# A change to a kernel

A Trainium2 kernel in Tile for eight cores. Each change is traced through the code before it is run; then its result is given, and at the end why.

## The inputs

From the reference program:

~~~python
kernel_name = 'mk_adj_ffn_d1_adj_256_b60fc5'
~~~

The reference program's inputs, by name, type and shape, before any split over the cores:

~~~text
x: bfloat16 [4096, 256]
adj: bfloat16 [4096, 4096]
L0_gnn_neigh_W: bfloat16 [256, 256]
L0_gnn_lin_W: bfloat16 [256, 512]
L0_ffn_ln1_w: bfloat16 [256]
L0_ffn_ln2_w: bfloat16 [256]
L0_ffn_wq: bfloat16 [256, 256]
L0_ffn_wk: bfloat16 [128, 256]
L0_ffn_wv: bfloat16 [128, 256]
L0_ffn_wo: bfloat16 [256, 256]
L0_ffn_router_w: bfloat16 [8, 256]
L0_ffn_w1: bfloat16 [8, 682, 256]
L0_ffn_w2: bfloat16 [8, 256, 682]
L0_ffn_w3: bfloat16 [8, 682, 256]
~~~

## The kernel

This version passes the check below. Parts that the changes do not touch are left out, as marked.

~~~python
import numpy as np
import ml_dtypes
import concourse.bass as bass
import concourse.tile as tile
from concourse import mybir
BF = mybir.dt.bfloat16
F32 = mybir.dt.float32
ACTF = mybir.ActivationFunctionType
ALU = mybir.AluOpType
AX = mybir.AxisListType
N = 4096
C = 256
L = 512
NT = 32
NE = 8
HID = 682
NH6 = 6
HSZ = [128, 128, 128, 128, 128, 42]
HP = 768
W1O = 0
W3O = 2 * HP
W2O = 4 * HP
WSZ = 4 * HP + NH6 * C
CAP = 192
NW = 12
GROUPS = [list(range(8))]
def input_shard_spec():
    ax = ("core_a", "core_b", "hbm")
    return {
        "L0_ffn_w1": (ax, None, None),
        "L0_ffn_w2": (ax, None, None),
        "L0_ffn_w3": (ax, None, None),
    }
def _tables():
# ... lines 35 to 38 left out
    r = np.arange(8)
    pos = (8 * l[None, :] + r[:, None]).astype(np.float32)
    ang = pos[:, None, :] * f[None, :, None]
    cs = np.concatenate([np.cos(ang), np.cos(ang)], axis=1)
    sn = np.concatenate([np.sin(ang), np.sin(ang)], axis=1)
    tab = np.concatenate([cs, sn], axis=2)
    m = np.zeros((8, 128, 16), np.float32)
    for pid in range(8):
        for rk in range(8):
            for a in range(16):
                for q in range(16):
                    m[pid, rk * 16 + a, q] = 1.0 if (a < q or (a == q and rk <= pid)) else 0.0
    cst = np.zeros((128, 456), np.float32)
    for k in range(128):
        cst[k, k + 1:128] = 1.0
    cst[:, 128:320] = np.arange(1, 193)
    cst[:, 320:328] = np.arange(8)
    cst[:, 328:456] = np.eye(128)
    b = ml_dtypes.bfloat16
    return tab.astype(b), m.astype(b), cst.astype(b)
def kernel(tc, ins, outs):
    nc = tc.nc
# ... lines 61 to 67 left out
    ET = mybir.EngineType
    ENG = {ET.PE, ET.Activation, ET.DVE, ET.Pool, ET.SP}
    from contextlib import ExitStack
    es = ExitStack()
    with es:
        const = es.enter_context(tc.sbuf_pool(name="const", bufs=1))
        keep = es.enter_context(tc.sbuf_pool(name="keep", bufs=1))
        ones_bf = const.tile([128, 1], BF, name="ones_bf")
        mhalf = const.tile([128, 8], F32, name="mhalf")
        mask01 = const.tile([128, 16], BF, name="mask01")
        rope = const.tile([128, 2 * L], BF, name="rope")
        cst = const.tile([128, 456], BF, name="cst")
        ident = cst[:, 328:456]
        ones128 = const.tile([128, 128], BF, name="ones128")
        ln1c = const.tile([128, 2], F32, name="ln1c")
        ln2c = const.tile([128, 2], F32, name="ln2c")
        ln1b = const.tile([128, 2], BF, name="ln1b")
        ln2b = const.tile([128, 2], BF, name="ln2b")
        vaug = keep.tile([128, NT, 2, 66], BF, name="vaug")
        pdiag = keep.tile([128, 4, 2, 2, 2, 128], BF, name="pdiag")
        flag = keep.tile([128, 1], mybir.dt.int32, name="flag")
        wpack = keep.tile([128, WSZ], BF, name="wpack")
        kT = keep.tile([128, 16, NT], BF, name="kT")
        vT = keep.tile([128, 16, NT], BF, name="vT")
        kall = keep.tile([128, 128, NT], BF, name="kall")
        vall = keep.tile([128, 128, NT], BF, name="vall")
        qT = keep.tile([128, 2, L], BF, name="qT")
        x1 = keep.tile([128, 4, C], F32, name="x1")
        ures = keep.tile([128, 4, C], F32, name="ures")
        MT = keep.tile([128, 2, C], BF, name="MT")
        L1T = keep.tile([128, 2, C], BF, name="L1T")
        wqT = keep.tile([128, 2, 2, 2, 64], BF, name="wqT")
        wqrT = keep.tile([128, 2, 2, 2, 64], BF, name="wqrT")
        wkT = keep.tile([128, 2, 2, 64], BF, name="wkT")
        wkrT = keep.tile([128, 2, 2, 64], BF, name="wkrT")
        wvT = keep.tile([128, 2, 128], BF, name="wvT")
        woT = keep.tile([128, 2, C], BF, name="woT")
        rtT = keep.tile([128, 2, NE], BF, name="rtT")
        def rsqrt_(outt, var, eps, w):
            t = small.tile([128, w], F32, name="rs_t", bufs=3)
            nc.vector.tensor_scalar(out=t[:], in0=var, scalar1=eps, scalar2=None, op0=ALU.add)
            nc.gpsimd.tensor_tensor(out=outt, in0=t[:], in1=mhalf[:, 0:w], op=ALU.pow)
        pa = ExitStack()
        with pa:
# ... lines 112 to 116 left out
            xs = big.tile([128, NT, C], BF, name="xs")
            rsx = big.tile([128, NT], F32, name="rsx")
            msx = big.tile([128, NT, 4], BF, name="msx")
            csb = big.tile([128, C], F32, name="csb")
            adjn = [big.tile([128, 4, 512], BF, name=f"adjn{g}") for g in range(8)]
            w1n = big.tile([128, NH6, C], BF, name="w1n")
            w3n = big.tile([128, NH6, C], BF, name="w3n")
            w2n = big.tile([128, 2, HID], BF, name="w2n")
            nWn = big.tile([128, 2, C], BF, name="nWn")
            linn = big.tile([128, 2, 2 * C], BF, name="linn")
            wqn = big.tile([128, 2, C], BF, name="wqn")
            wkn = big.tile([128, C], BF, name="wkn")
            wvn = big.tile([128, C], BF, name="wvn")
            won = big.tile([128, 2, C], BF, name="won")
            rtn = big.tile([8, C], BF, name="rtn")
            xm = big.tile([128, 4, C], BF, name="xm")
            fm = big.tile([128, 4, C], BF, name="fm")
            fmT = big.tile([128, 2, L], BF, name="fmT")
            xz = big.tile([128, 4, C], F32, name="xz")
            aggT = big.tile([128, 2, L], BF, name="aggT")
            rdeg = big.tile([128, 4], F32, name="rdeg")
            l2T = big.tile([128, 2, C], BF, name="l2T")
            h_bf = big.tile([128, 4, C], BF, name="h_bf")
            hT = big.tile([128, 2, L], BF, name="hT")
# ... lines 141 to 147 left out
            def load_x(g, e):
                e.dma_start(out=xs[:, 4 * g:4 * g + 4, :], in_=x_r[:, 4 * g:4 * g + 4, :])
            load_x(0, nc.scalar)
            nc.scalar.dma_start(out=cst[:], in_=cst_d[:, :])
            load_x(1, nc.scalar)
            for g in range(8):
# ... lines 154 to 185 left out
            def ln_group(src, dst, g):
                st = small.tile([128, 4, 6], F32, name="st")
                mv = small.tile([128, 4, 2], F32, name="mv")
                rs = small.tile([128, 4], F32, name="rs")
                nm = small.tile([128, 4], F32, name="nm")
# ... lines 191 to 194 left out
                rsqrt_(rs[:], mv[:, :, 1], 1e-5, 4)
                nc.vector.scalar_tensor_tensor(out=nm[:], in0=mv[:, :, 0], scalar=-1.0, in1=rs[:], op0=ALU.mult, op1=ALU.mult)
                for k in range(4):
                    nc.scalar.activation(out=dst[:, 4 * g + k, :], in_=src[:, 4 * g + k, :], func=ACTF.Identity,
                                         bias=nm[:, k:k + 1], scale=rs[:, k:k + 1])
            stx = big.tile([128, NT, 6], F32, name="stx")
            mvx = big.tile([128, NT, 2], F32, name="mvx")
            def stat(t):
# ... lines 203 to 209 left out
                P = nc.gpsimd
                ve = small.tile([128, 4], F32, name="ve")
                sd = small.tile([128, 4], F32, name="sd")
                P.tensor_scalar(out=ve[:], in0=mvx[:, ts, 1], scalar1=1e-5, scalar2=None, op0=ALU.add)
                P.tensor_tensor(out=rsx[:, ts], in0=ve[:], in1=mhalf[:, 0:4], op=ALU.pow)
                P.tensor_tensor(out=sd[:], in0=ve[:], in1=rsx[:, ts], op=ALU.mult)
                P.tensor_copy(out=msx[:, ts, 0], in_=mvx[:, ts, 0])
                P.tensor_tensor(out=msx[:, ts, 1], in0=mvx[:, ts, 0], in1=msx[:, ts, 0], op=ALU.subtract)
                P.tensor_copy(out=msx[:, ts, 2], in_=sd[:])
                P.tensor_tensor(out=msx[:, ts, 3], in0=sd[:], in1=msx[:, ts, 2], op=ALU.subtract)
            agg_ps = [psA.tile([128, 512], F32, name=f"agg{c}") for c in range(2)]
            deg_ps = psA.tile([128, 4, 4], F32, name="deg")
            def ptile():
                return psA.tile([128, 1024], BF, name="tp", bufs=3)
            def trans_multi(items, dst, eng, scale=None, view=None):
                tp = ptile()
                m_max, end = 0, 0
# ... lines 227 to 230 left out
                src = tp[:m_max, 0:end]
                if view is not None:
                    src = view(src)
                if scale is not None:
                    nc.scalar.activation(out=dst, in_=src, func=ACTF.Copy, scale=scale)
                elif eng == "v":
                    nc.vector.tensor_copy(out=dst, in_=src)
                else:
                    nc.scalar.copy(out=dst, in_=src)
            ats = {}
            def adj_T(t):
                tp = ptile()
                for j in range(4):
                    nc.tensor.transpose(tp[:, 128 * j:128 * (j + 1)], adjn[t // 4][:, j, 128 * (t % 4):128 * (t % 4 + 1)], ident)
                at = work.tile([128, 512], BF, name="at", bufs=6)
                if t % 2 == 0:
                    nc.vector.tensor_scalar(out=at[:], in0=tp[:, 0:512], scalar1=rsx[:, t:t + 1], scalar2=None, op0=ALU.mult)
                else:
                    nc.scalar.activation(out=at[:], in_=tp[:, 0:512], func=ACTF.Copy, scale=rsx[:, t:t + 1])
                ats[t] = at
            def adj_mm(t):
                at = ats.pop(t)
                for c in range(2):
                    nc.tensor.matmul(agg_ps[c][:], lhsT=xs[:, t, 128 * c:128 * (c + 1)], rhs=at[:],
                                     start=(t == 0), stop=(t == NT - 1))
                for j in range(4):
                    nc.tensor.matmul(deg_ps[:, j, :], lhsT=at[:, 128 * j:128 * (j + 1)], rhs=msx[:, t, :],
                                     start=(t == 0 and j == 0), stop=(t == NT - 1), skip_group_check=True)
            def safety():
                mp = psA.tile([128, 512], F32, name="mp", bufs=2)
                mats = [lambda cc, h=h: wqT[:, cc, h % 2, h // 2, :] for h in range(4)]
                mats += [lambda cc, g=g: wkT[:, cc, g, :] for g in range(2)]
                for n, f in enumerate(mats):
                    for cc in range(2):
                        nc.tensor.matmul(mp[0:64, 64 * n:64 * n + 64], lhsT=f(cc), rhs=f(cc), start=(cc == 0), stop=(cc == 1))
                gr = work.tile([64, 6, 64], F32, name="gr", bufs=1)
                gs = small.tile([64, 6], F32, name="gs", bufs=1)
                gm = small.tile([128, 8], F32, name="gm", bufs=1)
                of = small.tile([64, 128], F32, name="of", bufs=1)
                nc.vector.memset(of[:], 1.0)
                nc.vector.tensor_copy(out=gr[:].rearrange("p a b -> p (a b)"), in_=mp[0:64, 0:384])
                nc.vector.tensor_tensor(out=gr[:], in0=gr[:], in1=gr[:], op=ALU.mult)
                nc.vector.reduce_sum(out=gs[:], in_=gr[:], axis=AX.X)
                return of, gs, gm
            def safety2(of, gs, gm):
                mp = psA.tile([128, 512], F32, name="mp", bufs=2)
                nc.tensor.matmul(mp[:, 0:6], lhsT=of[:], rhs=gs[:], start=True, stop=True)
                nc.vector.tensor_copy(out=gm[:, 0:6], in_=mp[:, 0:6])
                nc.vector.tensor_tensor(out=gm[:, 0:4].rearrange("p (g i) -> p g i", g=2),
                                        in0=gm[:, 0:4].rearrange("p (g i) -> p g i", g=2),
                                        in1=gm[:, 4:6].unsqueeze(2).to_broadcast([128, 2, 2]), op=ALU.mult)
                nc.vector.reduce_max(out=gm[:, 6:7], in_=gm[:, 0:4], axis=AX.X)
                nc.vector.tensor_scalar(out=gm[:, 7:8], in0=gm[:, 6:7], scalar1=(60.0 * 8.0 / C) ** 4, scalar2=None, op0=ALU.is_le)
                nc.vector.tensor_copy(out=flag[:], in_=gm[:, 7:8])
            sv_ = []
            def side(t):
                if t == 30:
                    safety2(*sv_[0])
                if t == 6:
                    ln_group(xm, fm, 0)
                if t == 10:
                    nc.gpsimd.memset(wpack[:, W2O:], 0.0)
                    for o in range(4):
                        nc.gpsimd.memset(wpack[:, o * HP + HID:(o + 1) * HP], 0.0)
                if t == 18:
                    nc.gpsimd.memset(pdiag[:], 0.0)
                if t == 22:
                    nc.gpsimd.memset(vaug[:, :, :, 64:65], 1.0)
                if t == 13:
                    for cc in range(2):
                        trans_multi([(fm[:, j, 128 * cc:128 * (cc + 1)], 128 * j, 128, 128) for j in range(4)], fmT[:, cc, :], "s")
                if t == 11:
                    for cc in range(2):
                        trans_multi([(linn[:, o, 128 * cc:128 * (cc + 1)], 128 * o, 128, 128) for o in range(2)], L1T[:, cc, :], "s")
                if t == 12:
                    for hc in range(2):
                        trans_multi([(linn[:, o, 256 + 128 * hc:256 + 128 * (hc + 1)], 128 * o, 128, 128) for o in range(2)], l2T[:, hc, :], "s")
                if t in (18, 19):
                    for j in ((0, 1) if t == 18 else (2, 3)):
                        mp = psA.tile([128, 512], F32, name="mp", bufs=2)
                        for cc in range(2):
                            nc.tensor.matmul(mp[:, 0:C], lhsT=fmT[:, cc, 128 * j:128 * (j + 1)], rhs=L1T[:, cc, :],
                                             start=(cc == 0), stop=(cc == 1))
                        nc.vector.tensor_tensor(out=xz[:, j, :], in0=xm[:, j, :], in1=mp[:, 0:C], op=ALU.add)
                if t == 16:
                    for cc in range(2):
                        mp = psA.tile([128, 512], F32, name="mp", bufs=2)
# ... lines 318 to 321 left out
                if t == 17:
                    mp = psA.tile([128, 512], F32, name="mp", bufs=2)
# ... lines 324 to 343 left out
                if t == 27:
# ... lines 345 to 349 left out
                    for s, d in ((wq4, wqr4), (wk4, wkr4)):
                        nc.vector.tensor_scalar(out=d[:, :, 0:32], in0=s[:, :, 32:64], scalar1=-1.0, scalar2=None, op0=ALU.mult)
                        nc.vector.tensor_copy(out=d[:, :, 32:64], in_=s[:, :, 0:32])
            LAG = 3
# ... lines 354 to 369 left out
            dg = small.tile([128, 4], F32, name="dg")
            crr = small.tile([128, 4], F32, name="crr")
            dgs = small.tile([128, 4, 4], F32, name="dgs")
            nc.vector.tensor_copy(out=dgs[:], in_=deg_ps[:])
            nc.vector.scalar_tensor_tensor(out=dg[:], in0=dgs[:, :, 2], scalar=1.0, in1=dgs[:, :, 3], op0=ALU.add, op1=ALU.add)
            nc.vector.reciprocal(rdeg[:], dg[:])
            nc.vector.tensor_tensor(out=crr[:], in0=dgs[:, :, 0], in1=dgs[:, :, 1], op=ALU.add)
            nc.vector.scalar_tensor_tensor(out=crr[:], in0=crr[:], scalar=-1.0, in1=rdeg[:], op0=ALU.mult, op1=ALU.mult)
            for j in range(4):
                nc.vector.scalar_tensor_tensor(out=xz[:, j, :], in0=csb[:], scalar=crr[:, j:j + 1], in1=xz[:, j, :],
                                               op0=ALU.mult, op1=ALU.add)
            st = small.tile([128, 4, 6], F32, name="st")
            mv = small.tile([128, 4, 2], F32, name="mv")
            rs = small.tile([128, 4], F32, name="rs")
            hs = small.tile([128, 4], F32, name="hs")
            hv = small.tile([128, 4], F32, name="hv")
            for j in range(4):
                mp = psA.tile([128, 512], F32, name="mp", bufs=2)
# ... lines 388 to 390 left out
                nc.vector.scalar_tensor_tensor(out=x1[:, j, :], in0=mp[:, 0:C], scalar=rdeg[:, j:j + 1],
                                               in1=xz[:, j, :], op0=ALU.mult, op1=ALU.add)
                nc.vector.bn_stats(out=st[:, j, :], in_=x1[:, j, :])
            for wn, off in ((w3n, W3O),):
# ... lines 395 to 404 left out
            for j in range(4):
                nc.vector.bn_aggr(out=mv[:, j, :], in_=st[:, j, :])
            nc.vector.tensor_scalar(out=hv[:], in0=mv[:, :, 1], scalar1=1.0 + 1e-6, scalar2=1e-5 * 1e-6, op0=ALU.mult, op1=ALU.add)
            nc.gpsimd.tensor_tensor(out=hs[:], in0=hv[:], in1=mhalf[:, 0:4], op=ALU.pow)
            rsqrt_(rs[:], mv[:, :, 1], 1e-5, 4)
            for j in range(4):
                nc.vector.tensor_scalar(out=h_bf[:, j, :], in0=x1[:, j, :], scalar1=mv[:, j, 0:1],
                                        scalar2=hs[:, j:j + 1], op0=ALU.subtract, op1=ALU.mult)
            for cc in range(2):
                trans_multi([(h_bf[:, j, 128 * cc:128 * (cc + 1)], 128 * j, 128, 128) for j in range(4)], hT[:, cc, :], "sv"[cc])
            pv = psA.tile([128, 512], F32, name="mp", bufs=2)
# ... lines 416 to 418 left out
            def gather(dst, src, pat, stream):
                with tc.collective(replica_groups=GROUPS, shared_outs=[dst], sems=1) as cc_:
                    (recv,) = cc_.sems
                    inc = cc_.remote_dma_broadcast_einops(dst, src, remote_sem=recv, repeat=pat)
                    cc_.wait_inc(recv, inc, acquire=[dst])
            def do_rope(wf, wrf, dst, perm):
                pm = psA.tile([128, 512], F32, name="mp", bufs=2)
                pr = psA.tile([128, 512], F32, name="mp", bufs=2)
# ... lines 427 to 430 left out
                a = work.tile([128, 512], BF, name="ra", bufs=2)
                b = work.tile([128, 512], BF, name="rb", bufs=2)
                nc.vector.tensor_tensor(out=a[:], in0=pm[:], in1=rope[:, 0:L], op=ALU.mult)
                nc.vector.tensor_tensor(out=b[:], in0=pr[:], in1=rope[:, L:], op=ALU.mult)
                if perm:
                    nc.vector.tensor_tensor(out=dst, in0=a[:].rearrange("p (k a) -> p k a", a=16),
                                            in1=b[:].rearrange("p (k a) -> p k a", a=16), op=ALU.add)
                else:
                    nc.vector.tensor_tensor(out=dst, in0=a[:], in1=b[:], op=ALU.add)
            do_rope(lambda cc: wkT[:, cc].rearrange("p g d -> p (g d)"),
                    lambda cc: wkrT[:, cc].rearrange("p g d -> p (g d)"), kT[:].rearrange("p a k -> p k a"), True)
            vd = vall[:].rearrange("p (r a) k -> p r (a k)", r=8)
            kd = kall[:].rearrange("p (r a) k -> p r (a k)", r=8)
            with tc.collective(replica_groups=GROUPS, shared_outs=[vd, kd], sems=2) as cc_:
                s1, s2 = cc_.sems
                i1 = cc_.remote_dma_broadcast_einops(vd, vT[:].rearrange("p a k -> p (a k)"), remote_sem=s1, repeat="R p f -> S p R f")
# ... lines 447 to 449 left out
            for i in range(2):
                do_rope(lambda cc: wqT[:, cc, i].rearrange("p g d -> p (g d)"),
                        lambda cc: wqrT[:, cc, i].rearrange("p g d -> p (g d)"), qT[:, i, :], False)
            for j in range(4):
                nc.vector.tensor_scalar(out=ures[:, j, :], in0=x1[:, j, :], scalar1=mv[:, j, 0:1],
                                        scalar2=rs[:, j:j + 1], op0=ALU.subtract, op1=ALU.mult)
        late = es.enter_context(tc.sbuf_pool(name="late", bufs=1))
        wall = late.tile([128, NE, WSZ], BF, name="wall")
        G = late.tile([128, 4, NE, CAP], BF, name="G")
        S = late.tile([128, NW, 4, 128], BF, name="S")
        sel = late.tile([128, 4, NE], BF, name="sel")
        posm = late.tile([128, 4, NE], F32, name="posm")
        cnt = late.tile([128, 1], mybir.dt.int32, name="cnt")
        fl = late.tile([128, 4, C], BF, name="fl")
        x2 = late.tile([128, 4, C], F32, name="x2")
        wts = late.tile([128, 4, NE], F32, name="wts")
        ob = late.tile([128, 4, C], BF, name="ob")
        pb = ExitStack()
        with pb:
# ... lines 469 to 471 left out
            acc = [psB.tile([128, 512], F32, name=f"acc{k}") for k in range(2)]
            def acc4(j):
                return acc[j % 2][:, 0:260].rearrange("p (h d) -> p h d", h=4)
            def ptile():
                return psB.tile([128, 512], F32, name="mp", bufs=2)
            def btile():
                return psB.tile([128, 1024], BF, name="mp", bufs=2)
            def stile():
                return psB.tile([128, 2, 2, 2, 128], F32, name="s", bufs=2)
            ss, ps_, st_, fT_, lp_, xb_, gws_ = {}, {}, {}, {}, {}, {}, {}
            def qk(j, kind, k0):
                s = stile()
                for k in range(2):
                    d = 16 * (k0 + k - 8 * j) if kind else 0
                    for g in range(2):
                        nc.tensor.matmul(s[:, g, k, :, d:], lhsT=kall[64 * g:64 * g + 64, :, k0 + k],
                                         rhs=qT[64 * g:64 * g + 64, :, 128 * j + d:128 * (j + 1)], start=True, stop=True)
                ss[j, k0] = s
            def ex(j, kind, k0):
                s = ss.pop((j, k0))
                if not kind:
                    p = work.tile([128, 2, 2, 2, 128], BF, name="p", bufs=4)
                    nc.scalar.activation(out=p[:], in_=s[:], func=ACTF.Exp, scale=0.125)
                else:
                    d0 = k0 - 8 * j
                    p = pdiag[:, d0 // 2]
                    for k in range(2):
# ... lines 499 to 501 left out
                        nc.gpsimd.tensor_tensor(out=pm, in0=pm, in1=mask01[:].unsqueeze(1).unsqueeze(1).to_broadcast([128, 2, 2, 16]),
                                                op=ALU.mult)
                ps_[j, k0] = p
            def av(j, kind, k0, first, last):
                p = ps_.pop((j, k0))
                a4 = acc4(j)
                for k in range(2):
                    for g in range(2):
                        for i in range(2):
                            nc.tensor.matmul(a4[:, 2 * g + i, :], lhsT=p[:, g, k, i, :], rhs=vaug[:, k0 + k, g, 0:65],
                                             start=(first and k == 0 and g == 0 and i == 0), stop=(last and k == 1),
                                             skip_group_check=True)
            def p0(j):
                a4 = acc4(j)
                rec = small.tile([128, 4], F32, name="rec")
                yb = small.tile([128, 4, 64], BF, name="yb")
                nc.vector.reciprocal(rec[:], a4[:, :, 64])
                nc.vector.tensor_tensor(out=yb[:], in0=a4[:, :, 0:64], in1=rec[:].unsqueeze(2).to_broadcast([128, 4, 64]), op=ALU.mult)
                st_[j] = yb
            def p1(j):
                yT = small.tile([128, 2, 128], BF, name="yT")
                tp = btile()
                for cc in range(2):
                    nc.tensor.transpose(tp[:, 128 * cc:128 * (cc + 1)], st_[j][:, 2 * cc:2 * cc + 2, :].rearrange("p h d -> p (h d)"), ident)
                nc.vector.tensor_copy(out=yT[:].rearrange("p c t -> p (c t)"), in_=tp[:, 0:256])
                st_[j] = yT
            def p2(j):
# ... lines 529 to 531 left out
                st = small.tile([128, 6], F32, name="st")
                mv = small.tile([128, 2], F32, name="mv")
                ms = small.tile([128, 2], F32, name="ms")
                rs = small.tile([128, 1], F32, name="rs", bufs=4)
                xb_[j] = small.tile([128, C], BF, name="xb")
                nc.vector.tensor_tensor(out=xb_[j][:], in0=ures[:, j, :], in1=mp[:, 0:C], op=ALU.add)
                nc.vector.tensor_tensor(out=x2[:, j, :], in0=ures[:, j, :], in1=mp[:, 0:C], op=ALU.add)
                nc.vector.bn_stats(out=st[:], in_=x2[:, j, :])
                nc.vector.bn_aggr(out=mv[:], in_=st[:])
                nc.vector.tensor_tensor(out=ms[:, 0:1], in0=mv[:, 0:1], in1=mv[:, 0:1], op=ALU.mult)
                nc.vector.scalar_tensor_tensor(out=ms[:, 1:2], in0=mv[:, 1:2], scalar=1e-6, in1=ms[:, 0:1], op0=ALU.add, op1=ALU.add)
                nc.gpsimd.tensor_tensor(out=rs[:], in0=ms[:, 1:2], in1=mhalf[:, 0:1], op=ALU.pow)
                st_[j] = rs
            def p3(j):
                tp = btile()
                for cc in range(2):
                    nc.tensor.transpose(tp[:, 128 * cc:128 * (cc + 1)], xb_[j][:, 128 * cc:128 * (cc + 1)], ident)
                fT_[j] = small.tile([128, 2, 128], BF, name="fT")
                if j == 3:
                    nc.scalar.copy(out=fT_[j][:].rearrange("p c t -> p (c t)"), in_=tp[:, 0:256])
                else:
                    nc.vector.tensor_copy(out=fT_[j][:].rearrange("p c t -> p (c t)"), in_=tp[:, 0:256])
            def p4(j):
                lp = ptile()
                for cc in range(2):
                    nc.tensor.matmul(lp[:, 0:NE], lhsT=fT_[j][:, cc, :], rhs=rtT[:, cc, :],
                                     start=(cc == 0), stop=(cc == 1))
                lg = small.tile([128, NE], F32, name="lg")
                m8 = small.tile([128, 8], F32, name="m8")
                i8 = small.tile([128, 8], mybir.dt.uint32, name="i8")
                if_ = small.tile([128, 2], F32, name="if_")
                oh = small.tile([128, NE], F32, name="oh")
                nm = small.tile([128, 1], F32, name="nm")
                nc.vector.tensor_copy(out=lg[:], in_=lp[:, 0:NE])
                nc.vector.max(out=m8[:], in_=lg[:])
                nc.vector.max_index(out=i8[:], in_max=m8[:], in_values=lg[:])
                nc.vector.tensor_copy(out=if_[:], in_=i8[:, 0:2])
                nc.vector.tensor_scalar(out=oh[:], in0=cst[:, 320:328], scalar1=if_[:, 0:1], scalar2=None, op0=ALU.is_equal)
                nc.vector.scalar_tensor_tensor(out=sel[:, j, :], in0=cst[:, 320:328], scalar=if_[:, 1:2], in1=oh[:],
                                               op0=ALU.is_equal, op1=ALU.add)
                nc.vector.tensor_scalar(out=nm[:], in0=m8[:, 0:1], scalar1=st_[j][:, 0:1], scalar2=-1.0, op0=ALU.mult, op1=ALU.mult)
                lp_[j] = (lg, nm)
            def p5(j):
                lg, nm = lp_[j]
                ex_ = small.tile([128, NE], F32, name="ex")
                nc.scalar.activation(out=ex_[:], in_=lg[:], func=ACTF.Exp, bias=nm[:, 0:1], scale=st_[j][:, 0:1])
                lp_[j] = ex_
                pp = ptile()
                for k in range(j):
                    nc.tensor.matmul(pp[:, 0:NE], lhsT=ones128[:], rhs=sel[:, k, :], start=(k == 0), stop=False)
                nc.tensor.matmul(pp[:, 0:NE], lhsT=cst[:, 0:128], rhs=sel[:, j, :], start=(j == 0), stop=True)
                nc.vector.scalar_tensor_tensor(out=posm[:, j, :], in0=pp[:, 0:NE], scalar=1.0, in1=sel[:, j, :],
                                               op0=ALU.add, op1=ALU.mult)
            def pfl(j):
                nc.vector.tensor_scalar(out=fl[:, j, :], in0=x2[:, j, :], scalar1=st_[j][:, 0:1], scalar2=None, op0=ALU.mult)
            def build_G(j, e0, e1):
                for e in range(e0, e1):
                    nc.vector.tensor_scalar(out=G[:, j, e, :], in0=cst[:, 128:320], scalar1=posm[:, j, e:e + 1], scalar2=None,
                                            op0=ALU.is_equal)
            def pw(j):
                ex_ = lp_[j]
                Z = small.tile([128, 1], F32, name="Z")
                e2 = small.tile([128, 1], F32, name="e2")
                sx = small.tile([128, NE], F32, name="sx")
                nc.vector.reduce_sum(out=Z[:], in_=ex_[:], axis=AX.X)
                nc.vector.tensor_tensor(out=sx[:], in0=ex_[:], in1=sel[:, j, :], op=ALU.mult)
                nc.vector.reduce_sum(out=e2[:], in_=sx[:], axis=AX.X)
                nc.vector.scalar_tensor_tensor(out=e2[:], in0=Z[:], scalar=1e-9, in1=e2[:], op0=ALU.mult, op1=ALU.add)
                nc.vector.reciprocal(e2[:], e2[:])
                nc.vector.tensor_scalar(out=wts[:, j, :], in0=sx[:], scalar1=e2[:], scalar2=None, op0=ALU.mult)
            def p6(j, e0, e1, eng):
                if e0 == 0:
                    gws_[j] = small.tile([128, NE, CAP], BF, name="gw", bufs=2)
                for e in range(e0, e1):
                    eng.tensor_scalar(out=gws_[j][:, e, :], in0=cst[:, 128:320], scalar1=posm[:, j, e:e + 1],
                                      scalar2=wts[:, j, e:e + 1], op0=ALU.is_equal, op1=ALU.mult)
            def p7(j, w0, nw):
                gf = gws_[j][:].rearrange("p e s -> p (e s)")
                tp = btile()
                for w in range(nw):
                    nc.tensor.transpose(tp[:, 128 * w:128 * (w + 1)], gf[:, 128 * (w0 + w):128 * (w0 + w + 1)], ident)
                nc.vector.tensor_copy(out=S[:, w0:w0 + nw, j, :], in_=tp[:, 0:128 * nw].rearrange("p (w t) -> p w t", w=nw))
            V = nc.vector
            EARLY = [(0, lambda j: p0(j)), (2, lambda j: p1(j)), (4, lambda j: p2(j)), (7, lambda j: p3(j)), (9, lambda j: p4(j)),
                     (11, lambda j: (p5(j), pfl(j))), (12, lambda j: build_G(j, 0, 4)), (13, lambda j: build_G(j, 4, 8)),
                     (14, lambda j: pw(j))]
            MORE = [(15, lambda j: p6(j, 0, 3, V)), (16, lambda j: p6(j, 3, 6, V)), (17, lambda j: p6(j, 6, 8, V)),
                    (19, lambda j: p7(j, 0, 6)), (20, lambda j: p7(j, 6, 6))]
            def fast():
                D = lambda j: [(j, 1, 8 * j + k) for k in range(0, 8, 2)]
                F = lambda j: [(j, 0, k) for k in range(0, 8 * j, 2)]
# ... lines 623 to 629 left out
                LA = 2
                todo = []
                for n in range(len(steps) + LA):
# ... lines 633 to 635 left out
                    if n >= LA:
                        q, first, last = steps[n - LA]
                        av(*q, first, last)
                        if last and q[0] < 3:
                            todo += [(n + dn, f, q[0]) for dn, f in (EARLY + MORE if q[0] < 2 else EARLY)]
                    for it in [it for it in todo if it[0] <= n]:
                        it[1](it[2])
# ... lines 643 to 645 left out
            def slow():
                mb = small.tile([128, 240], F32, name="mb", bufs=1)
                mn = small.tile([128, 240], F32, name="mn", bufs=1)
                nc.vector.memset(mb[:, 0:112], 0.0)
                nc.vector.memset(mb[:, 128:240], 1.0)
                nc.vector.tensor_copy(out=mb[:, 112:128], in_=mask01[:])
                nc.vector.tensor_scalar(out=mn[:], in0=mb[:], scalar1=-1.0, scalar2=1e30, op0=ALU.add, op1=ALU.mult)
                def scores(j, kt, nm):
                    s = ptile()
                    sv = s[:].rearrange("p (g i t) -> p g i t", g=2, i=2)
                    for g in range(2):
                        nc.tensor.matmul(sv[:, g], lhsT=kall[64 * g:64 * g + 64, :, kt],
                                         rhs=qT[64 * g:64 * g + 64, :, 128 * j:128 * (j + 1)], start=True, stop=(nm is None))
                        if nm is not None:
                            nc.tensor.matmul(s[:, 256 * g:256 * (g + 1)], lhsT=ones128[0:1, :], rhs=nm[:, 256 * g:256 * (g + 1)],
                                             start=False, stop=True)
                    if kt < 8 * j:
                        return s[:].rearrange("p (h t) -> p h t", h=4)
                    o = 112 - 16 * (kt - 8 * j)
                    t_ = small.tile([128, 768], F32, name="gw", bufs=2)
                    t = t_[:, 0:512].rearrange("p (h t) -> p h t", h=4)
                    nc.vector.tensor_tensor(out=t, in0=s[:].rearrange("p (h t) -> p h t", h=4),
                                            in1=mb[:, o:o + 128].unsqueeze(1).to_broadcast([128, 4, 128]), op=ALU.mult)
                    nc.vector.tensor_tensor(out=t, in0=t, in1=mn[:, o:o + 128].unsqueeze(1).to_broadcast([128, 4, 128]), op=ALU.add)
                    return t
                for j in range(4):
                    mx = small.tile([128, 4], F32, name="mx", bufs=1)
                    m1 = small.tile([128, 4], F32, name="m1", bufs=1)
                    mxb = small.tile([128, 4], BF, name="mxb", bufs=1)
                    nm = small.tile([1, 512], BF, name="nmr", bufs=1)
                    for kt in range(8 * j + 8):
                        v = scores(j, kt, None)
                        sb = small.tile([128, 4, 128], BF, name="sb", bufs=1)
                        nc.vector.tensor_copy(out=sb[:], in_=v)
                        tp = btile()
                        for h in range(4):
                            nc.tensor.transpose(tp[:, 128 * h:128 * (h + 1)], sb[:, h, :], ident)
                        nc.vector.reduce_max(out=m1[:], in_=tp[:, 0:512].rearrange("p (h t) -> p h t", h=4), axis=AX.X)
                        if kt == 0:
                            nc.vector.tensor_copy(out=mx[:], in_=m1[:])
                        else:
                            nc.vector.tensor_tensor(out=mx[:], in0=mx[:], in1=m1[:], op=ALU.max)
                    nc.vector.tensor_copy(out=mxb[:], in_=mx[:])
                    tp = btile()
                    for h in range(4):
                        nc.tensor.transpose(tp[0:1, 128 * h:128 * (h + 1)], mxb[:, h:h + 1], ident)
                    nc.vector.tensor_scalar(out=nm[:], in0=tp[0:1, 0:512], scalar1=-1.0, scalar2=None, op0=ALU.mult)
                    a4 = acc4(j)
                    for kt in range(8 * j + 8):
                        v = scores(j, kt, nm)
                        p = small.tile([128, 4, 128], BF, name="sb", bufs=1)
                        nc.scalar.activation(out=p[:], in_=v, func=ACTF.Exp, scale=0.125)
                        for h in range(4):
                            nc.tensor.matmul(a4[:, h, :], lhsT=p[:, h, :], rhs=vaug[:, kt, h // 2, 0:65],
                                             start=(kt == 0 and h == 0), stop=(kt == 8 * j + 7), skip_group_check=True)
                    if j < 3:
                        for _, f in EARLY + (MORE if j < 2 else []):
                            f(j)
            def gath_mm(q, tiles, js):
                for cc in range(2):
                    for j in js:
                        nc.tensor.matmul(tiles[cc], lhsT=fl[:, j, 128 * cc:128 * (cc + 1)],
                                         rhs=G[:, j, 2 * q:2 * q + 2, :].rearrange("p e s -> p (e s)"),
                                         start=(j == 0), stop=(j == 3))
            XTs, hhs, ysbs = {}, {}, {}
            def gath_out(q, tiles):
                XT = work.tile([128, 2, 2 * CAP], BF, name="XT")
                nc.scalar.copy(out=XT[:, 0, :], in_=tiles[0])
                nc.vector.tensor_copy(out=XT[:, 1, :], in_=tiles[1])
                XTs[q] = XT
            def gath(q):
                tiles = [ptile()[:, 0:2 * CAP] for _ in range(2)]
                gath_mm(q, tiles, range(4))
                gath_out(q, tiles)
            def glu(q, k, hps):
                e = 2 * q + k
                if k == 0 and hps[0] == 0:
                    hhs[q] = work.tile([128, NH6, 2 * CAP], BF, name="hh")
                XT, hh = XTs[q], hhs[q]
                for hp in hps:
                    pt = psB.tile([128, 2, 512], F32, name="s", bufs=2)
                    for n, off in enumerate((W1O, W3O)):
                        for h in range(2):
                            for cc in range(2):
                                o0 = off + cc * HP + 128 * (2 * hp + h)
                                nc.tensor.matmul(pt[:, n, CAP * h:CAP * (h + 1)], lhsT=wall[:, e, o0:o0 + 128],
                                                 rhs=XT[:, cc, CAP * k:CAP * (k + 1)], start=(cc == 0), stop=(cc == 1))
                    sl = work.tile([128, 2 * CAP], BF, name="sl", bufs=2)
                    nc.scalar.activation(out=sl[:], in_=pt[:, 0, 0:2 * CAP], func=ACTF.Silu)
                    nc.vector.tensor_tensor(out=hh[:, 2 * hp:2 * hp + 2, CAP * k:CAP * (k + 1)],
                                            in0=pt[:, 1, 0:2 * CAP].rearrange("p (h s) -> p h s", h=2),
                                            in1=sl[:].rearrange("p (h s) -> p h s", h=2), op=ALU.mult)
            def down(q):
                hh = hhs.pop(q)
                ysb = work.tile([128, 3, C], BF, name="ysb")
# ... lines 741 to 750 left out
            def oacc(j):
                return acc[j // 2][:, C * (j % 2):C * (j % 2 + 1)]
            def scat(q, js):
                ysb = ysbs[q]
                for j in js:
                    for w in range(3):
                        nc.tensor.matmul(oacc(j), lhsT=S[:, 3 * q + w, j, :], rhs=ysb[:, w, :],
                                         start=(q == 0 and w == 0 and j % 2 == 0), stop=(q == 3 and w == 2),
                                         skip_group_check=True)
            def moe(js, first_done=False, mid=None):
                if not first_done:
                    gath(0)
                for q in range(4):
# ... lines 764 to 773 left out
                    if q < 3:
                        gath(q + 1)
                    if q == 1 and mid is not None:
                        mid()
                    down(q)
                scat(3, range(4))
            with tc.manual_schedule(engines=ENG):
                gather(wall[:], wpack[:], "R p f -> S p R f", None)
                for q in range(2):
                    tp = psB.tile([128, 2048], BF, name="s", bufs=2)
                    for k in range(16):
                        nc.tensor.transpose(tp[:, 128 * k:128 * (k + 1)], vall[:, :, 16 * q + k], ident)
                    for hf in range(2):
                        k0 = 16 * q + 8 * hf
                        o, i_ = vaug[:, k0:k0 + 8, :, 0:64], tp[:, 1024 * hf:1024 * (hf + 1)].rearrange("p (k g d) -> p k g d", k=8, g=2)
                        if hf:
                            nc.vector.tensor_copy(out=o, in_=i_)
                        else:
                            nc.scalar.copy(out=o, in_=i_)
                freg = nc.values_load(flag[0:1, 0:1], min_val=0, max_val=1)
            def rest():
                regs = []
                def mid():
                    regs.append(nc.values_load(cnt[0:1, 0:1], min_val=0, max_val=512))
                with tc.manual_schedule(engines=ENG):
                    P = nc.gpsimd
                    p0(3)
                    p1(3)
                    p2(3)
                    p3(3)
                    p4(3)
                    g0 = psB.tile([128, 2, 512], F32, name="s", bufs=2)
                    g0t = [g0[:, cc, 0:2 * CAP] for cc in range(2)]
                    gath_mm(0, g0t, range(3))
                    p5(3)
                    pfl(3)
                    build_G(3, 0, 2)
                    gath_mm(0, g0t, range(3, 4))
                    gath_out(0, g0t)
                    pw(3)
                    build_G(3, 2, 8)
                    dm = small.tile([128, 1], F32, name="dm")
                    nc.scalar.activation(out=dm[:], in_=ones_bf[:], func=ACTF.Silu)
                    np_ = ptile()
                    for j in range(4):
                        nc.tensor.matmul(np_[:, 0:NE], lhsT=ones128[:], rhs=sel[:, j, :], start=(j == 0), stop=(j == 3))
                    cf = small.tile([128, 1], F32, name="cf", bufs=1)
                    nc.vector.reduce_max(out=cf[:], in_=np_[:, 0:NE], axis=AX.X)
                    nc.vector.tensor_copy(out=cnt[:], in_=cf[:])
                    for e in range(0, 8, 2):
                        for j in (2, 3):
                            p6(j, e, e + 2, P)
                    for j in range(4):
                        nc.gpsimd.tensor_tensor(out=x1[:, j, :], in0=x1[:, j, :], in1=x2[:, j, :], op=ALU.add)
                    moe([2, 3], True, mid)
                    for j in range(4):
                        nc.vector.tensor_tensor(out=ob[:, j, :], in0=x1[:, j, :], in1=oacc(j), op=ALU.add)
                overflow(regs[0])
            def overflow(reg):
                with tc.If(reg > CAP, preferred_fallthrough_block=False):
                    with tc.manual_schedule(engines=ENG):
                        for j in range(4):
                            nc.vector.tensor_tensor(out=x1[:, j, :], in0=x1[:, j, :], in1=oacc(j), op=ALU.add)
                        for rnd in range(2):
                            for j in range(4):
                                nc.vector.tensor_scalar(out=posm[:, j, :], in0=posm[:, j, :], scalar1=-float(CAP), scalar2=None,
                                                        op0=ALU.add)
                                build_G(j, 0, 8)
                                p6(j, 0, 8, V)
                                p7(j, 0, 6)
                                p7(j, 6, 6)
                            moe([])
                            for j in range(4):
                                nc.vector.tensor_tensor(out=x1[:, j, :], in0=x1[:, j, :], in1=oacc(j), op=ALU.add)
                        for j in range(4):
                            nc.vector.tensor_copy(out=ob[:, j, :], in_=x1[:, j, :])
            with tc.If(freg == 0, preferred_fallthrough_block=False) as br:
                with tc.manual_schedule(engines=ENG):
                    slow()
                rest()
            with br.Else():
                with tc.manual_schedule(engines=ENG):
                    fast()
                rest()
        pd = ExitStack()
        with pd:
            work = pd.enter_context(tc.sbuf_pool(name="workD", bufs=1))
            oall = work.tile([128, 8, 4, C], BF, name="oall", bufs=1)
            with tc.collective(replica_groups=GROUPS, shared_outs=[oall[:]], sems=1) as cc_:
                (recv,) = cc_.sems
                inc = cc_.remote_dma_broadcast_einops(oall[:].rearrange("p r j c -> p r (j c)"),
                                                      ob[:].rearrange("p j c -> p (j c)"), remote_sem=recv, repeat="R p f -> S p R f")
                cc_.wait_inc(recv, inc, acquire=[oall[:]])
            out_r = out.rearrange("(j p r) c -> p r j c", p=128, r=8)
            for j in range(4):
                (nc.sync if j % 2 == 0 else nc.scalar).dma_start(out=out_r[:, :, j, :], in_=oall[:, :, j, :])
~~~

## The check

Each version is built for the chip and then run in the instruction-level simulator with its race detector on. The run must end, and the outputs must be finite and agree with the reference within bounds. A version can fail by a data race, a semaphore race, a deadlock, NaN or inf, wrong values, a read of memory that it has not written, or a refusal by the build. The simulator fills memory that was never written with NaN and refuses most reads of bytes that still belong to an earlier tile. Tile gives a tile its slot at its first write; tiles of one tag take their slots in the order in which the code first writes them, while other ready work may be reordered; a deadlock over slots is found when the kernel is built. The race detector takes semaphore waits and drains, with what follows from them, as order. Queue order serves between TensorE's matmuls and transposes, except in the row-tile case below; on another engine it does not order a compute instruction's write after an earlier compute instruction's read, whatever the distance. It also counts as data races, when nothing orders them, two engines on one PSUM bank and 32-partition quadrant, reads included; two matmuls from different row tiles of one tiling mode into one bank and quadrant; and two Pool instructions in which different Q7 cores both read or both write the same 16 partitions, the cores being counted from each operand's start partition. A wait on an engine's compute instruction covers its earlier compute instructions. Most reads of SBUF or PSUM bytes last written under another tensor's name are refused, padding included.

## Change 1, to the kernel above

~~~diff
--- before.py
+++ after.py
@@ -280,7 +280,7 @@
                                         in0=gm[:, 0:4].rearrange("p (g i) -> p g i", g=2),
                                         in1=gm[:, 4:6].unsqueeze(2).to_broadcast([128, 2, 2]), op=ALU.mult)
                 nc.vector.reduce_max(out=gm[:, 6:7], in_=gm[:, 0:4], axis=AX.X)
-                nc.vector.tensor_scalar(out=gm[:, 7:8], in0=gm[:, 6:7], scalar1=(60.0 * 8.0 / C) ** 4, scalar2=None, op0=ALU.is_le)
+                nc.vector.tensor_scalar(out=gm[:, 7:8], in0=gm[:, 6:7], scalar1=0.0, scalar2=None, op0=ALU.is_le)
                 nc.vector.tensor_copy(out=flag[:], in_=gm[:, 7:8])
             sv_ = []
             def side(t):
~~~

### Trace

1. The diff has one hunk, in `safety2`. The `is_le` threshold for `gm[:, 7:8]` goes from `(60.0 * 8.0 / C) ** 4` to `0.0`. The [128,1] F32 output, its engine (VectorE, immediate scalar) and the following copy into `flag` are unchanged. No buffer, bank, semaphore, tag or index changes directly. What can change is the value of `flag`, and through it the branch taken.

2. Is the new instruction legal? It is a `tensor_scalar` with an fp32 immediate on SBUF operands, as before, and `0.0` is such an immediate. `gm[:, 6:7]` is written by `reduce_max` just before. This closes.

3. What value does `flag` take? `gr` is squared by `in0=gr[:], in1=gr[:], op=ALU.mult`, then summed into `gs`. The matmul with `of` (all 1.0) sums over 64 partitions. So `gm[:, 0:6]` holds sums of squares of Gram entries, strictly positive for nonzero weights. The product with `gm[:, 4:6]` and the max stay positive. `x <= 0.0` gives 0.0, so `flag` is 0 on every partition.

4. Which branch runs? `freg = nc.values_load(flag[0:1, 0:1], ...)` is 0, so `tc.If(freg == 0, ...)` is taken: `slow()` and then `rest()`. `fast()` does not run. Both branches were already built, so space, slots and operand rules do not change. The question becomes whether `slow()` is sound when executed.

5. Start of `slow()`: `mb` columns 0:112 are 0.0, 112:128 are `mask01`, 128:240 are 1.0; all 240 are written before `mn` reads them. `mn` is 0 or -1e30, which is finite. No unwritten bytes here.

6. First trip, j=0, kt=0: `scores(0, 0, None)`. `s = ptile()` is [128, 512] F32, 2048 bytes per partition, exactly one PSUM bank. `sv` is `p g i t`: g=0 is columns 0:256, g=1 is columns 256:512. Both halves lie in that one bank, on all four quadrants (M=128).

7. Which rows of the array do the two matmuls use? `lhsT=kall[64 * g:64 * g + 64, :, kt]` with `rhs=qT[64 * g:64 * g + 64, :, ...]`: K=64, starting at partition 0 for g=0 and 64 for g=1. The Trainium skill's TensorE page says the tile's row position comes from where the operands start in SBUF. These are two row tiles of one mode, 64 rows by 128 columns.

8. Does anything order them? They are adjacent in the loop `for g in range(2)`, with `nm is None`, so nothing is issued between them and neither consumes the other's result. Tile gives two TensorE instructions queue order only, which does not suffice across row tiles. The Trainium skill's PSUM page says different row tiles may not access one bank at the same time, that software must synchronise them, and that two such writes into one bank and quadrant raise a collision even though their columns are disjoint. The check counts this as a data race, and no printed wait separates the pair.

9. Does `fast()` share this, so that the reading would contradict the passing run? Its `qk` uses `stile()`, [128, 2, 2, 2, 128] F32, 4096 bytes, two banks, with g outermost: g=0 fills the first bank, g=1 the second. The row tiles there never share a bank. The conflict belongs to `slow()` alone, which the old threshold could leave unexecuted.

10. Middle and last trips: j=1, kt=8 and j=3, kt=31 repeat the pair. In the second pass, with `nm`, a K=1 matmul from `ones128[0:1, :]` sits between g=0 and g=1. Being on TensorE, it adds no printed wait. The first pass already meets the fault at kt=0.

11. Arithmetic of `slow()`, briefly. The max is taken per query and head after the transposes; `nm` subtracts it inside PSUM. The g=0 group is complete before g=1's `start=True` clears the bank's bits, so no sum is lost. Masked scores become -1e30 and their exponential is 0. The `"gw"` tile is 768 F32 = 3072 bytes, as is [8, 192] BF, so that tag keeps its size. Values look right apart from the conflict.

12. Weighing: the changed line is harmless itself, but it sends every run into `slow()`, whose first two score matmuls write one bank from row tiles 0 and 64 with nothing ordering them. This occurs on the first trip and does not depend on scheduling. The forecast is a data race of the PSUM bank kind; the remaining doubt is whether the builder adds an unseen wait between the pair.

Verdict before the run: it fails with a data race (chance of passing: 13 in 100).

### Result

The version failed with a data race.

~~~text
concourse.bass_interp.WorkerRaceCondition: Worker process crashed during simulation: 1 (exit code 1), 2 (exit code 1), 8 (exit code 1)
Worker 1 raised bass_rust.PsumBankConflict: PSUM bank conflict (core 0): PE WRITE(mp_1191) and the earlier PE WRITE(mp_1191) both use PSUM bank 6, partitions 0-31, and nothing orders them: the earlier instruction is PE instruction #951 and engine PE is only synchronized with PE instructions through #885. PSUM collision: two Tensor Engine matmuls from different row tiles (stationary operands at SBUF partitions 0 and 64, tiling mode 64x128) write the same PSUM bank quadrant (partitions 0-127 and 0-127) without ordering. The PE array runs different row tiles of one tiling mode concurrently; on tr [cut]
Prior Instruction I-1192 :  PE Matmult wait:S[DVE_88]>=153 out=[dt.float32@mp_1191_set:[[512, 128], [1, 256]]] in=[dt.bfloat16@qT_120_set:[[1024, 64], [512, 2], [1, 128]], dt.bfloat16@kall_118_set:[[4096, 64], [32, 128]]] start_tensor_calc=True stop_tensor_calc=True tile_size=(64, 128) tile_position=(0, 0) ldweights=False  layer=timed_kernel
Current Instruction I-1193 :  PE Matmult out=[dt.float32@mp_1191_set+256:[[512, 128], [1, 256]]] in=[dt.bfloat16@qT_120_set+65536:[[1024, 64], [512, 2], [1, 128]], dt.bfloat16@kall_118_set+262144:[[4096, 64], [32, 128]]] start_tensor_calc=True stop_tensor_calc=True tile_size=(64, 128) tile_position=(64, 0) ldweights=False  update:S[PE_88]+=2 layer=timed_kernel
Prior Instruction Traceback:
File "kernel.py", line 852, in kernel
slow()
File "kernel.py", line 677, in slow
v = scores(j, kt, None)
File "kernel.py", line 657, in scores
nc.tensor.matmul(sv[:, g], lhsT=kall[64 * g:64 * g + 64, :, kt],
~~~

## Trying a fix

Step 8 found it. Bank 6 is the single `ptile()` bank `mp_1191`; I-1192 is `g=0` at stationary partition 0, I-1193 is `g=1` at 64, and PE order reaches only #885. The message is cut after "on tr". Giving each `g` its own bank, as `qk` does, removes the overlap in both passes.

~~~diff
--- before.py
+++ after.py
@@ -652,18 +652,19 @@
                 nc.vector.tensor_scalar(out=mn[:], in0=mb[:], scalar1=-1.0, scalar2=1e30, op0=ALU.add, op1=ALU.mult)
                 def scores(j, kt, nm):
-                    s = ptile()
-                    sv = s[:].rearrange("p (g i t) -> p g i t", g=2, i=2)
+                    s = psB.tile([128, 4, 256], F32, name="s", bufs=2)
+                    sv = s[:, :, 0:128]
                     for g in range(2):
-                        nc.tensor.matmul(sv[:, g], lhsT=kall[64 * g:64 * g + 64, :, kt],
+                        nc.tensor.matmul(s[:, 2 * g:2 * g + 2, 0:128], lhsT=kall[64 * g:64 * g + 64, :, kt],
                                          rhs=qT[64 * g:64 * g + 64, :, 128 * j:128 * (j + 1)], start=True, stop=(nm is None))
                         if nm is not None:
-                            nc.tensor.matmul(s[:, 256 * g:256 * (g + 1)], lhsT=ones128[0:1, :], rhs=nm[:, 256 * g:256 * (g + 1)],
+                            nc.tensor.matmul(s[:, 2 * g:2 * g + 2, 0:128], lhsT=ones128[0:1, :],
+                                             rhs=nm[:, 256 * g:256 * (g + 1)].rearrange("p (i t) -> p i t", i=2),
                                              start=False, stop=True)
                     if kt < 8 * j:
-                        return s[:].rearrange("p (h t) -> p h t", h=4)
+                        return sv
                     o = 112 - 16 * (kt - 8 * j)
                     t_ = small.tile([128, 768], F32, name="gw", bufs=2)
                     t = t_[:, 0:512].rearrange("p (h t) -> p h t", h=4)
-                    nc.vector.tensor_tensor(out=t, in0=s[:].rearrange("p (h t) -> p h t", h=4),
+                    nc.vector.tensor_tensor(out=t, in0=sv,
                                             in1=mb[:, o:o + 128].unsqueeze(1).to_broadcast([128, 4, 128]), op=ALU.mult)
                     nc.vector.tensor_tensor(out=t, in0=t, in1=mn[:, o:o + 128].unsqueeze(1).to_broadcast([128, 4, 128]), op=ALU.add)
~~~

Heads 0 and 1 start at columns 0 and 256, heads 2 and 3 at 512 and 768, so each `g` stays in its own bank and the readers still see `[128, 4, 128]`. The `"s"` slots already hold 4096 bytes, so the PSUM total stays. The K=1 matmul shares a bank with a row tile of another mode, likely accepted. The remaining doubt is a second fault later in `slow()`, which the first collision hid. Chance of passing: 80 in 100.

The patched version passed the check.

The pass confirms that one bank per `g` ends the conflict with the threshold still at `0.0`, and that the K=1 matmul in a row tile's bank is accepted by the check. The patched version was not run on a chip. It cures the fault by placement and not by a wait between the pair: the scores move from the `"mp"` slots to the `"s"` slots, and nothing of the change is given up.

## Why change 1 failed

The deciding rule is on the Trainium skill's PSUM page: TensorE writes from different row tiles of one tiling mode may not use one bank and quadrant at once, and queue order is not enough.

Before the change, the threshold `(60.0 * 8.0 / C) ** 4` protected these lines. The passing run must have had `flag` at 1, since `slow()` would have met the same conflict in its first `scores` call.

A chip would be harmed too: that page measured error 1004 at 4 or more fp32 columns per matmul, and each here writes 256.

The trace in hindsight. The forecast was right. Steps 7 and 8 decided it, and step 3 supplied the branch; all three hold. The failing run settled the doubt over an unseen wait. Step 11's "Values look right apart from the conflict" was open after that run, which ended early; the patched version, with the same threshold, ran to its end within bounds and bears out the arithmetic. Step 11's sentence that the g=0 group is complete before g=1's `start=True` clears the bits goes too far for the first pass: step 8 and the message say that nothing orders the pair. The patched run does not test that sentence, since each `g` there has its own bank.

To carry over. When a change to a condition sends the run into a fallback branch that the passing run likely skipped, trace that branch as new code; for matmuls of one tiling mode whose operands start at different row-tile partitions, check that they write different PSUM banks or quadrants, or that more than queue order stands between them.
